# A change to a kernel

A Trainium2 kernel in raw Bass. Each change is traced through the code before it is run; then its result is given, and at the end why.

## The inputs

From the reference program:

~~~python
kernel_name = 'mk_decoder_postln_d4_seqx_r8_5c126a'
~~~

The reference program's inputs, by name, type and shape:

~~~text
x: float32 [8, 128, 128]
ctx_768: float32 [8, 77, 96]
mask_BxS_bf1: bool [8, 128]
mask_BxS2_bf1: bool [8, 77]
L0_attn_Wq: float32 [128, 128]
L0_attn_Wk: float32 [128, 128]
L0_attn_Wv: float32 [128, 128]
L0_xattn_Wq: float32 [128, 1024]
L0_xattn_Wk: float32 [96, 1024]
L0_xattn_Wv: float32 [96, 1024]
L0_xattn_Wo: float32 [1024, 128]
L0_xattn_bo: float32 [128]
L0_ffn_W1: float32 [128, 512]
L0_ffn_b1: float32 [512]
L0_ffn_A1: float32 [3, 128, 8]
L0_ffn_B1: float32 [3, 8, 512]
L0_ffn_R1: float32 [128, 3]
L0_ffn_W2: float32 [512, 128]
L0_ffn_b2: float32 [128]
L0_ffn_A2: float32 [3, 512, 8]
L0_ffn_B2: float32 [3, 8, 128]
L0_ffn_R2: float32 [512, 3]
L1_attn_qkv_w: float32 [384, 128]
L1_attn_qkv_b: float32 [384]
L1_attn_proj_w: float32 [128, 128]
L1_attn_proj_b: float32 [128]
L1_xattn_Wq: float32 [128, 1024]
L1_xattn_Wk: float32 [96, 1024]
L1_xattn_Wv: float32 [96, 1024]
L1_xattn_Wo: float32 [1024, 128]
L1_xattn_bo: float32 [128]
L1_ffn_clip_x: float32 [1]
L1_ffn_clip_down: float32 [1]
L1_ffn_w_gate: float32 [352, 128]
L1_ffn_w_up: float32 [352, 128]
L1_ffn_w_down: float32 [128, 352]
L2_attn_Wq: float32 [128, 128]
L2_attn_Wk: float32 [128, 128]
L2_attn_Wv: float32 [256, 128]
L2_attn_Wg: float32 [256, 128]
L2_attn_Wo: float32 [128, 256]
L2_attn_g_norm_w: float32 [64]
L2_xattn_Wq: float32 [128, 128]
L2_xattn_Wk: float32 [96, 128]
L2_xattn_Wv: float32 [96, 128]
L2_xattn_W_film_in: float32 [128, 256]
L2_xattn_b_film_in: float32 [256]
L2_xattn_W_film_out: float32 [128, 256]
L2_xattn_b_film_out: float32 [256]
L2_xattn_g_norm_in: float32 [128]
L2_xattn_b_norm_in: float32 [128]
L2_xattn_g_norm_out: float32 [128]
L2_xattn_b_norm_out: float32 [128]
L2_xattn_g_ffn: float32 [128]
L2_xattn_b_ffn: float32 [128]
L2_xattn_W1: float32 [128, 512]
L2_xattn_b1: float32 [512]
L2_xattn_W2: float32 [512, 128]
L2_xattn_b2: float32 [128]
L2_xattn_log_dt: float32 [128]
L2_xattn_A_re: float32 [128, 64]
L2_xattn_A_im: float32 [128, 64]
L2_xattn_C_re: float32 [128, 64]
L2_xattn_C_im: float32 [128, 64]
L2_xattn_D_skip: float32 [128]
L2_xattn_mod_gate: float32 []
L2_ffn_Wg: float32 [16, 128]
L2_ffn_We_gate: float32 [16, 64, 128]
L2_ffn_We_up: float32 [16, 64, 128]
L2_ffn_We_down: float32 [16, 128, 64]
L2_ffn_Ws_gate: float32 [256, 128]
L2_ffn_Ws_up: float32 [256, 128]
L2_ffn_Ws_down: float32 [128, 256]
L2_ffn_Wsg: float32 [1, 128]
L3_attn_wq: float32 [128, 128]
L3_attn_wk: float32 [128, 128]
L3_attn_wv: float32 [128, 128]
L3_attn_wo: float32 [128, 128]
L3_xattn_Wq: float32 [128, 512]
L3_xattn_Wk: float32 [96, 512]
L3_xattn_Wv: float32 [96, 512]
L3_xattn_Wo: float32 [512, 128]
L3_xattn_bo: float32 [128]
L3_ffn_W_r: float32 [128, 128]
L3_ffn_W_k: float32 [128, 128]
L3_ffn_W_v: float32 [128, 128]
L3_ffn_mu_r: float32 [128]
L3_ffn_mu_k: float32 [128]
~~~

## The kernel

This version passes the check below. Parts that the changes do not touch are left out, as marked.

~~~python
from contextlib import ExitStack
import concourse.bass as bass
from concourse import mybir
F32 = mybir.dt.float32
ALU = mybir.AluOpType
ACT = mybir.ActivationFunctionType
AX = mybir.AxisListType.X
B, S, D = 8, 128, 128
SK, DC = 77, 96
SLOTS = range(4)
HALVES = B // len(SLOTS)
GH = 8
# ... lines 13 to 33 left out
LATE = {
# ... lines 35 to 38 left out
    "l2x_maskf": (128, 616), "l2x_tmaskf": (128, 8),
    "l2f_wr": (128, 17), "l2f_gate": (128, 1280), "l2f_up": (128, 1280), "l2f_down": (128, 1280),
    "l2f_sel": (17, 1280),
    "l3a_w": (128, 512), "l3a_wv": (128, 128), "l3a_wo": (128, 128), "l3a_cos": (128, 128),
# ... lines 43 to 49 stand in the diff
COL = {n: i for i, n in enumerate([
    "l0x_bo", "l1x_bo", "l3x_bo", "l1a_bp", "clip_x", "clip_down", "g_in", "b_in", "g_ffn", "b_ffn",
    "g_out", "b_out", "b2", "gate", "mu_r", "mu_k", "log_dt", "d_skip"])}
LOAD_ORDER = [
    ["cols", "l0a_w", "ident", "center", "mean", "ones_row"],
    ["l0x_wq", "l0x_wk", "l0x_wv", "l0x_wo"],
    ["l0f_ar1", "l0f_w1", "l0f_b1", "l0f_ar2", "l0f_w2", "l0f_b2"],
# ... lines 57 to 63 stand in the diff
    ["l3x_wq", "l3x_wk", "l3x_wv", "l3x_wo"],
    ["l3f_w"],
]
LOAD_NAMES = ["l0a", "l0x", "l0f", "l1a", "l1x", "l1f", "l2a", "l2x", "l2f", "l3a", "l3x", "l3f"]
LOAD_LAST = ["l2f", "l3a", "l3x", "l3f"]
def st_norm(p):
    return f"pe:{p}cent act:{p}sq pe:{p}var act:{p}lnv act:{p}rstd dve:{p}x".split()
# ... lines 71 to 103 left out
def st_film():
    top = [f"dve:l2x.{n}{r}" for r in range(TOP_K // 8) for n in ("top", "cut")]
    return ["pe:l2x.qk", "pe:l2x.v", "act:l2x.qc", "dve:l2x.kc", "pe:l2x.scores", "dve:l2x.vc", "dve:l2x.scaled",
            "pool:l2x.work", *top, *"""dve:l2x.nmax act:l2x.exp dve:l2x.picked dve:l2x.sum
            dve:l2x.rsum dve:l2x.rmean dve:l2x.probs dve:l2x.mean pe:l2x.meanT act:l2x.meanTc pe:l2x.ct act:l2x.ctc
# ... lines 109 to 115 stand in the diff
    steps = """pe:l2f.route dve:l2f.nmax act:l2f.exp act:l2f.expw dve:l2f.w1 dve:l2f.w dve:l2f.top dve:l2f.two
        dve:l2f.cut dve:l2f.sel dve:l2f.sum dve:l2f.rsum dve:l2f.gates pe:l2f.gT act:l2f.gTc""".split()
    for g in range(5):
        steps += [f"pe:l2f.gu{g}", f"act:l2f.silu{g}", f"dve:l2f.u{g}", f"dve:l2f.hw{g}"]
# ... lines 120 to 129 left out
class Events:
# ... lines 131 to 139 left out
        self.last = {}
    def rank(self, name):
        return self.ranks[name]
    def value(self, eng, n, s):
        return (n + s // 4 * self.total[eng]) * (16 if eng == "sp" else 1)
    def after(self, name, s):
        eng, n = self.where[name]
        return self.sems[eng][s % 4], self.value(eng, n, s)
    def done(self, name, s):
        eng, n = self.where[name]
        assert self.last.get((eng, s), 0) == n - 1, f"{name} is out of order"
        self.last[eng, s] = n
        return self.sems[eng][s % 4], 16 if eng == "sp" else 1
# ... lines 153 to 168 left out
class Memory:
    def __init__(self, nc, ctx):
        def sb(name, shape):
            return ctx.enter_context(nc.sbuf_tensor(name, shape, F32))
# ... lines 173 to 180 left out
        self.toeplitz = self.early[:, :].rearrange("p (d t) -> p d t", d=D)
        self.x_all = sb("x_all", [128, B, S])
        self.ctx_all = sb("ctx_all", [DC, B, SK])
        self.carried = sb("carried", [128, B, 384])
        self.work = sb("work", [128, 4, 3176])
        self.y = HALVES * [sb(f"y{s}", [128, S]) for s in SLOTS]
        self.sq = HALVES * [sb(f"sq{s}", [128, S]) for s in SLOTS]
        self.rstd = HALVES * [sb(f"rstd{s}", [128, S]) for s in SLOTS]
        self.x = [self.x_all[:, b, :] for b in range(B)]
        self.ctx = [self.ctx_all[:, b, :] for b in range(B)]
# ... lines 191 to 203 stand in the diff
        mm, tr = nc.tensor.matmul, nc.tensor.transpose
        V = nc.vector
        G = nc.gpsimd
        ident = W["ident"]
        loaded = {n: ctx.enter_context(nc.semaphore(f"loaded_{n}")) for n in ["inputs", *LOAD_NAMES]}
        count = {n: 16 * len(g) for n, g in zip(LOAD_NAMES, LOAD_ORDER)}
        count["inputs"] = 16 * 2
# ... lines 211 to 217 stand in the diff
        nums = [q.num for v in sems.values() for q in v]
        cleared = range(min(nums), max(nums) + 1)
        assert len(cleared) == len(nums)
        def A(s):
            return M.ps[s][:, 0, :]
        def Bk(s):
            return M.ps[s][:, 1, :]
        def wk(s, a, n, rows=128):
            return M.work[0:rows, s % 4, a:a + n]
        def sm(s, a, n, rows=128):
            return M.small[s][0:rows, a:a + n]
        def bc(ap, shape):
            return ap.broadcast_to(shape)
# ... lines 231 to 240 left out
        def norm_pe(pe, E, s, p, y):
            yield E.rank(p + "cent")
            pe.wait_ge(*E.after(y, s))
            mm(A(s)[:, 0:128], W["center"], M.y[s][:, :], start=True, stop=True).then_inc(*E.done(p + "cent", s))
            yield E.rank(p + "var")
            pe.wait_ge(*E.after(p + "sq", s))
            mm(A(s)[:, 128:256], W["mean"], M.sq[s][:, :], start=True, stop=True).then_inc(*E.done(p + "var", s))
# ... lines 248 to 261 left out
        def l0a_pe(pe, E, s):
# ... lines 263 to 276 left out
            tr(Bk(s)[:, 128:256], wk(s, 384, 128), ident).then_inc(*E.done("l0a.probsT", s))
# ... lines 278 to 281 left out
        def l0a_act(act, E, s):
            yield E.rank("l0a.qkv")
            act.wait_ge(*E.after("l0a.proj", s))
            act_fn(wk(s, 0, 384), A(s)[:, 0:384], ACT.Copy).then_inc(*E.done("l0a.qkv", s))
# ... lines 286 to 291 left out
            act_fn(wk(s, 512, 128), Bk(s)[:, 128:256], ACT.Copy).then_inc(*E.done("l0a.probsTc", s))
        def l0a_dve(dve, E, s):
            yield E.rank("l0a.max")
            dve.wait_ge(*E.after("l0a.logits", s))
            V.tensor_reduce(sm(s, 0, 1), Bk(s)[:, 0:128], AX, ALU.max, negate=True).then_inc(*E.done("l0a.max", s))
# ... lines 297 to 306 left out
        def cross_pe(pe, E, s, p, heads, x):
# ... lines 308 to 356 left out
            pe.wait_ge(*E.after(f"{p}.{heads // GH - 1}.out", s))
# ... lines 358 to 362 left out
        def cross_act(act, E, s, p, heads):
            for g in range(heads // GH):
# ... lines 365 to 367 left out
                act_fn(wk(s, 0, 512), A(s), ACT.Copy).then_inc(*E.done(q + "qc", s))
                yield E.rank(q + "vc")
                act.wait_ge(*E.after(q + "v", s))
                act_fn(wk(s, 1024, 512, SK), A(s)[0:SK, :], ACT.Copy).then_inc(*E.done(q + "vc", s))
# ... lines 372 to 377 left out
                act_fn(wk(s, 0, 512, SK), A(s)[0:SK, :], ACT.Copy).then_inc(*E.done(q + "probsTa", s))
                yield E.rank(q + "out")
                act.wait_ge(*E.after(q + "av", s))
                act_fn(wk(s, 2152 + g * 512, 512), A(s), ACT.Copy).then_inc(*E.done(q + "out", s))
        def cross_dve(dve, E, s, p, heads):
            for g in range(heads // GH):
# ... lines 384 to 391 left out
                V.tensor_reduce(r3(sm(s, 0, GH), 2), scores, AX, ALU.max).then_inc(*E.done(q + "max", s))
# ... lines 393 to 399 left out
                V.tensor_reduce(sm(s, 8, GH), r3(probs, GH), AX, ALU.add).then_inc(*E.done(q + "sum", s))
# ... lines 401 to 418 left out
        def mole_pe(pe, E, s, x):
            if s == 0:
                pe.wait_ge(loaded["l0f"], count["l0f"])
            for k, chunks, at in (("1", 1, 0), ("2", 4, 128)):
# ... lines 423 to 426 left out
                for c in range(chunks):
                    src = M.x[s][:, :] if k == "1" else wk(s, 160 + c * 128, 128)
# ... lines 429 to 432 left out
                tr(Bk(s)[0:25, 256:384], wk(s, 0, 25), ident).then_inc(*E.done(q + "zT", s))
# ... lines 434 to 447 left out
        def mole_act(act, E, s):
            for k in "12":
# ... lines 450 to 457 left out
                act_fn(wk(s, 32, 128, 25), Bk(s)[0:25, 256:384], ACT.Copy).then_inc(*E.done(q + "zTc", s))
# ... lines 459 to 462 left out
        def mole_dve(dve, E, s, x):
            for k in "12":
# ... lines 465 to 469 left out
                V.tensor_reduce(sm(s, 0, 1), gz[:, 24:27], AX, ALU.max, negate=True).then_inc(*E.done(q + "max", s))
# ... lines 471 to 516 left out
        def flow_act(act, E, s):
# ... lines 518 to 532 left out
            act_fn(wk(s, 1152, 256), A(s)[:, 0:256], ACT.Copy).then_inc(*E.done("l1a.kvTc", s))
        def flow_dve(dve, E, s, x):
# ... lines 535 to 542 left out
            V.tensor_reduce(sm(s, 0, 2), r3(wk(s, 0, 256), 2), AX, ALU.add).then_inc(*E.done("l1a.sums", s))
# ... lines 544 to 559 left out
            V.tensor_reduce(sm(s, 4, 2), r3(wk(s, 640, 256), 2), AX, ALU.add).then_inc(*E.done("l1a.sums2", s))
# ... lines 561 to 577 left out
            V.tensor_reduce(sm(s, 8, 1), wk(s, 896, 128), AX, ALU.max, negate=True).then_inc(*E.done("l1a.srcmax", s))
# ... lines 579 to 586 left out
            V.tensor_scalar(sm(s, 10, 1), sm(s, 9, 1), 1.0 / S, None, ALU.mult).then_inc(*E.done("l1a.srcn", s))
# ... lines 588 to 617 left out
        def ffn_up_dve(dve, E, s):
# ... lines 619 to 631 left out
            V.tensor_tensor(M.carried[:, s, :], wk(s, 128, 384), Bk(s)[:, 0:384], ALU.mult).then_inc(*E.done("l1f.h", s))
# ... lines 633 to 658 left out
        def ret_pe(pe, E, s, x):
# ... lines 660 to 668 left out
            mm(Bk(s), M.x[s][:, :], W["l2a_vg"], start=True, stop=True).then_inc(*E.done("l2a.vg", s))
# ... lines 670 to 682 left out
            tr(A(s)[:, 128:256], wk(s, 2432, 128), ident).then_inc(*E.done("l2a.ogT", s))
# ... lines 684 to 688 left out
        def ret_act(act, E, s):
            yield E.rank("l2a.vgc")
            act.wait_ge(*E.after("l2a.vg", s))
            act_fn(wk(s, 768, 512), Bk(s), ACT.Copy).then_inc(*E.done("l2a.vgc", s))
# ... lines 693 to 706 left out
            act_fn(wk(s, 2560, 256), A(s)[:, 0:256], ACT.Copy).then_inc(*E.done("l2a.ogTc", s))
# ... lines 708 to 722 left out
        def ret_dve(dve, E, s, x):
# ... lines 724 to 728 left out
            V.tensor_tensor(wk(s, 1280, 512), A(s), W["l2a_decay"], ALU.mult).then_inc(*E.done("l2a.decayed", s))
            yield E.rank("l2a.ms")
            dve.wait_ge(*E.after("l2a.sq", s))
            V.tensor_reduce(sm(s, 0, 4), r3(wk(s, 1792, 256), 4), AX, ALU.add).then_inc(*E.done("l2a.ms", s))
# ... lines 733 to 744 left out
        def ret_pool(pool, E, s):
# ... lines 746 to 755 left out
            G.tensor_tensor(wk(s, 2048, 256), wk(s, 2048, 256), W["l2a_gn"], ALU.mult).then_inc(*E.done("l2a.gw", s))
        def film_pe(pe, E, s, x):
# ... lines 758 to 762 left out
            mm(A(s)[:, 128:128 + SK], W["l2x_wk"], M.ctx[s][:, :], start=True, stop=True).then_inc(*E.done("l2x.qk", s))
            yield E.rank("l2x.v")
            mm(Bk(s)[0:SK, 0:128], M.ctx[s][:, :], W["l2x_wv"], start=True, stop=True).then_inc(*E.done("l2x.v", s))
# ... lines 766 to 771 left out
            pe.wait_ge(*E.after("l2x.mean", s))
            tr(Bk(s)[0:SK, 128:256], wk(s, 1308, SK), ident).then_inc(*E.done("l2x.meanT", s))
# ... lines 774 to 785 left out
            yield E.rank("l2x.cent")
            mm(Bk(s)[:, 0:128], W["center"], M.x[s][:, :], start=True, stop=True).then_inc(*E.done("l2x.cent", s))
            yield E.rank("l2x.var")
            pe.wait_ge(*E.after("l2x.sq", s))
# ... lines 790 to 796 stand in the diff
            act_fn(wk(s, 0, 128), A(s)[:, 0:128], ACT.Copy).then_inc(*E.done("l2x.qc", s))
            yield E.rank("l2x.exp")
            act.wait_ge(*E.after("l2x.nmax", s))
            for h in range(4):
# ... lines 801 to 804 left out
            act_fn(wk(s, 1385, 128, SK), Bk(s)[0:SK, 128:256], ACT.Copy).then_inc(*E.done("l2x.meanTc", s))
            yield E.rank("l2x.ctc")
            act.wait_ge(*E.after("l2x.ct", s))
            act_fn(wk(s, 1513, 128), Bk(s)[:, 256:384], ACT.Copy).then_inc(*E.done("l2x.ctc", s))
# ... lines 809 to 823 left out
            act.wait_ge(*E.after("l2x.uT", s))
            act_fn(M.carried[:, s, 0:128], A(s)[:, 0:128], ACT.Copy)\
                .then_inc(*E.done("l2x.usave", s))
        def film_dve(dve, E, s):
# ... lines 828 to 839 left out
            V.scalar_tensor_tensor(r3(wk(s, 384, 4 * SK), 4), r3(A(s)[:, 0:4 * SK], 4), 32 ** -0.5,
                                   bc(mask, [128, 4, SK]), ALU.mult, ALU.add).then_inc(*E.done("l2x.scaled", s))
            for r in range(TOP_K // 8):
                yield E.rank(f"l2x.top{r}")
                dve.wait_ge(*E.after("l2x.work" if r == 0 else f"l2x.cut{r - 1}", s))
# ... lines 845 to 863 left out
            V.tensor_reduce(sm(s, 80, 4), r3(wk(s, 1000, 4 * SK), 4), AX, ALU.add).then_inc(*E.done("l2x.sum", s))
# ... lines 865 to 878 left out
            V.tensor_reduce(wk(s, 1308, SK), wk(s, 1000, 4 * SK).rearrange("p (h k) -> p k h", h=4), AX, ALU.add)\
                .then_inc(*E.done("l2x.mean", s))
# ... lines 881 to 885 left out
            V.tensor_scalar(wk(s, 2153, 128), wk(s, 2153, 128), M.col("g_in"), M.col("b_in"), ALU.mult, ALU.add)\
                .then_inc(*E.done("l2x.modm", s))
            yield E.rank("l2x.mod0")
            dve.wait_ge(*E.after("l2x.modm", s))
            dve.wait_ge(*E.after("l2x.filmc", s))
            V.scalar_tensor_tensor(wk(s, 2281, 128), wk(s, 1641, 128), 1.0, wk(s, 2153, 128), ALU.add, ALU.mult)\
# ... lines 892 to 905 stand in the diff
            for j in range(4):
                c = slice(j * 128, j * 128 + 128)
                mm(Bk(s)[:, c], W["l2x_w1"][:, c], wk(s, 640, 128), start=True, stop=False)
                last = mm(Bk(s)[:, c], W["l2x_b1"][:, c], W["ones_row"], start=False, stop=True)
            last.then_inc(*E.done("l2y.w1", s))
            yield E.rank("l2y.w2")
            pe.wait_ge(*E.after("l2y.gelu", s))
# ... lines 913 to 915 left out
            last.then_inc(*E.done("l2y.w2", s))
            yield from norm_pe(pe, E, s, "l2ym.", "l2y.t")
        def film_out_act(act, E, s):
            yield from norm_act(act, E, s, "l2yn.")
            yield E.rank("l2y.gelu")
            act.wait_ge(*E.after("l2y.w1", s))
            act_fn(wk(s, 768, 512), Bk(s), ACT.Gelu).then_inc(*E.done("l2y.gelu", s))
# ... lines 923 to 930 stand in the diff
            V.tensor_tensor(wk(s, 384, 128), wk(s, 384, 128), M.carried[:, s, 256:384], ALU.add)\
                .then_inc(*E.done("l2y.mod", s))
            yield E.rank("l2y.xt")
            dve.wait_ge(*E.after("l2y.mod", s))
            V.tensor_tensor(M.y[s][:, :], wk(s, 384, 128), M.x[s][:, :], ALU.add).then_inc(*E.done("l2y.xt", s))
            yield E.rank("l2yn.x")
            dve.wait_ge(*E.after("l2yn.rstd", s))
            V.tensor_tensor(wk(s, 512, 128), A(s)[:, 0:128], M.rstd[s][:, :], ALU.mult).then_inc(*E.done("l2yn.x", s))
            yield E.rank("l2y.h")
            dve.wait_ge(*E.after("l2yn.x", s))
            V.tensor_scalar(wk(s, 640, 128), wk(s, 512, 128), M.col("g_ffn"), M.col("b_ffn"), ALU.mult, ALU.add)\
                .then_inc(*E.done("l2y.h", s))
            yield E.rank("l2y.t")
            dve.wait_ge(*E.after("l2y.w2", s))
            V.scalar_tensor_tensor(M.y[s][:, :], A(s)[:, 0:128], M.col("b2"), M.y[s][:, :], ALU.add, ALU.add)\
                .then_inc(*E.done("l2y.t", s))
# ... lines 947 to 951 left out
            V.tensor_scalar(wk(s, 512, 128), wk(s, 512, 128), M.col("g_out"), M.col("b_out"), ALU.mult, ALU.add)\
                .then_inc(*E.done("l2y.xg", s))
            yield E.rank("l2y.y")
            dve.wait_ge(*E.after("l2y.xg", s))
            V.tensor_tensor(M.y[s][:, :], wk(s, 512, 128), M.x[s][:, :], ALU.add).then_inc(*E.done("l2y.y", s))
        def moe_pe(pe, E, s, x):
# ... lines 958 to 964 left out
            tr(Bk(s)[0:17, 0:128], sm(s, 44, 17), ident).then_inc(*E.done("l2f.gT", s))
# ... lines 966 to 981 left out
        def moe_act(act, E, s):
# ... lines 983 to 989 left out
            act_fn(wk(s, 0, 128, 17), Bk(s)[0:17, 0:128], ACT.Copy).then_inc(*E.done("l2f.gTc", s))
# ... lines 991 to 994 left out
        def moe_dve(dve, E, s, x):
# ... lines 996 to 1000 left out
            V.tensor_reduce(sm(s, 80, 1), A(s)[:, 0:16], AX, ALU.max, negate=True).then_inc(*E.done("l2f.nmax", s))
# ... lines 1002 to 1022 left out
            V.tensor_reduce(sm(s, 81, 1), sm(s, 44, 16), AX, ALU.add).then_inc(*E.done("l2f.sum", s))
# ... lines 1024 to 1041 left out
        def l3a_pe(pe, E, s, x):
# ... lines 1043 to 1057 left out
            tr(Bk(s)[:, 256:384], wk(s, 896, 128), ident).then_inc(*E.done("l3a.probsT", s))
# ... lines 1059 to 1064 left out
        def l3a_act(act, E, s):
            yield E.rank("l3a.v")
            act.wait_ge(*E.after("l3a.proj", s))
            act_fn(wk(s, 768, 128), Bk(s)[:, 0:128], ACT.Copy).then_inc(*E.done("l3a.v", s))
# ... lines 1069 to 1074 left out
            act_fn(wk(s, 1024, 128), Bk(s)[:, 256:384], ACT.Copy).then_inc(*E.done("l3a.probsTc", s))
            yield E.rank("l3a.out")
            act.wait_ge(*E.after("l3a.av", s))
            act_fn(wk(s, 1152, 128), Bk(s)[:, 384:512], ACT.Copy).then_inc(*E.done("l3a.out", s))
        def l3a_dve(dve, E, s, x):
# ... lines 1080 to 1084 left out
            V.tensor_reduce(sm(s, 0, 1), Bk(s)[:, 128:256], AX, ALU.max).then_inc(*E.done("l3a.max", s))
            yield E.rank("l3a.nmax")
            dve.wait_ge(*E.after("l3a.max", s))
            V.tensor_scalar(sm(s, 1, 1), sm(s, 0, 1), -D ** -0.5, None, ALU.mult).then_inc(*E.done("l3a.nmax", s))
# ... lines 1089 to 1145 left out
        def store_pe(pe, E, s, x):
            yield E.rank("out.T")
            pe.wait_ge(*E.after(x, s))
            tr(A(s)[:, 256:384], M.x[s][:, :], ident).then_inc(*E.done("out.T", s))
        def store_act(act, E, s):
            yield E.rank("out.c")
            act.wait_ge(*E.after("out.T", s))
            act_fn(M.sq[s][:, :], A(s)[:, 256:384], ACT.Copy).then_inc(*E.done("out.c", s))
        def store_sp(sp, E, s):
            yield E.rank("out.stored")
            sp.wait_ge(*E.after("out.c", s))
# ... lines 1157 to 1159 left out
            sp.wait_ge(*E.after("out.stored", s))
        low = sum(c for n, (_, c) in LATE.items() if n.startswith(("l2a", "l2x")))
        T = M.late[:, low:low + sum(LATE[n][1] for g in LOAD_LAST for n in LOAD_ORDER[LOAD_NAMES.index(g)])]
        zpow = T[:, 0:2048].rearrange("p (b c n) -> p b c n", b=16, c=2)
        upow = T[:, 2048:3072].rearrange("p (a c n) -> p a c n", a=8, c=2)
        prod = [T[:, 3072 + 2048 * k:5120 + 2048 * k].rearrange("p (b m) -> p b m", b=16) for k in range(2)]
        q_raw = T[:, 7168:8320]
        T = M.carried[:, :, :].rearrange("p a b -> p (a b)")
# ... lines 1168 to 1174 stand in the diff
            n, clock, pace = [0], [-5.0], [0.5]
            def link(ins):
                n[0] += 1
                ins.then_inc(prep_dve, 1)
                clock[0] += pace[0] if clock[0] >= 0 else 0.01
                stands.append(clock[0])
                yield clock[0]
                dve.wait_ge(prep_dve, n[0])
            yield clock[0]
            tt, ts = V.tensor_tensor, V.tensor_scalar
# ... lines 1185 to 1191 stand in the diff
            yield from link(ts(tmp[:, 2, :], tmp[:, 1, :], 1.0 / TWO_PI, ROUND, ALU.mult, ALU.add))
            yield from link(ts(tmp[:, 2, :], tmp[:, 2, :], ROUND, None, ALU.subtract))
            yield from link(V.scalar_tensor_tensor(tmp[:, 3, :], tmp[:, 2, :], -TWO_PI_HI, tmp[:, 1, :], ALU.mult, ALU.add))
            yield from link(V.scalar_tensor_tensor(tmp[:, 3, :], tmp[:, 2, :], TWO_PI_HI - TWO_PI, tmp[:, 3, :], ALU.mult, ALU.add))
# ... lines 1196 to 1206 left out
            def cmul(out, a, b, m):
# ... lines 1208 to 1212 left out
                yield from link(tt(parts[3], a[1], b[0], ALU.mult))
                tt(out[0], parts[0], parts[1], ALU.subtract)
                yield from link(tt(out[1], parts[2], parts[3], ALU.add))
            def one(v):
# ... lines 1217 to 1228 stand in the diff
            zm = tmp[:, 14:16, :]
            yield from link(ts(zm[:, 0, :], z[:, 0, :], 1.0, None, ALU.subtract))
            yield from link(V.tensor_copy(zm[:, 1, :], z[:, 1, :]))
            yield from cmul(one(tmp[:, 16:18, :]), one(ssm[:, 2:4, :]), one(zm), 1)
            conj = tmp[:, 18:20, :]
            V.tensor_copy(conj[:, 0, :], ssm[:, 0, :])
            ts(conj[:, 1, :], ssm[:, 1, :], -1.0, None, ALU.mult)
            yield from link(tt(tmp[:, 20:22, :], ssm[:, 0:2, :], ssm[:, 0:2, :], ALU.mult))
# ... lines 1237 to 1247 stand in the diff
            yield from link(ts(upow[:, :, 1, :], upow[:, :, 1, :], -1.0, None, ALU.mult))
            marks["upow"] = n[0]
# ... lines 1250 to 1258 stand in the diff
            c = COL["mu_r"]
            ts(M.omu[:, :], W["cols"][:, c:c + 2], -1.0, 1.0, ALU.mult, ALU.add)
            ts(W["l2x_maskf"], M.masks[:, 0:B * SK], 1.0, 1e30, ALU.subtract, ALU.mult)
            yield from link(V.tensor_copy(W["l2x_tmaskf"], M.masks[:, B * SK:]))
# ... lines 1263 to 1281 left out
        def prep_act_steps(act):
            yield -5
            act.wait_ge(loaded["l0a"], count["l0a"])
            act_fn(tmp[:, 39, 0:1], M.col("log_dt"), ACT.Exp).then_inc(prep_act, 1)
            yield -1
            act.wait_ge(prep_dve, marks["angles"])
            act_fn(tmp[:, 5, :], tmp[:, 0, :], ACT.Exp).then_inc(prep_act, 1)
            act_fn(tmp[:, 6, :], tmp[:, 3, :], ACT.Sin).then_inc(prep_act, 1)
            act_fn(tmp[:, 7, :], tmp[:, 4, :], ACT.Sin).then_inc(prep_act, 1)
        def prep_pool_steps(pool):
            for a in range(8):
                yield stands[marks["upow"] + a - 1] - 0.5 * (SUM_PACE if a else 0)
                pool.wait_ge(prep_dve, marks["upow"])
                if a >= 2:
                    pool.wait_ge(prep_dve, marks["upow"] + a - 1)
# ... lines 1297 to 1305 stand in the diff
            ["dve:xmax"])
        with nc.Block() as block:
            @block.vector
            def _(dve):
                def program(s):
                    yield from l0a_dve(dve, E, s)
                    yield from norm_dve(dve, E, s, "n0a.")
                    yield from cross_dve(dve, E, s, "l0x", 16)
                    yield from norm_dve(dve, E, s, "n0x.")
                    yield from mole_dve(dve, E, s, "n0x.x")
                    yield from norm_dve(dve, E, s, "n0f.")
                    yield from flow_dve(dve, E, s, "n0f.x")
                    yield from norm_dve(dve, E, s, "n1a.")
                    yield from cross_dve(dve, E, s, "l1x", 16)
                    yield from norm_dve(dve, E, s, "n1x.")
                    yield E.rank("xmax")
                    dve.wait_ge(*E.after("n1x.x", s))
                    V.tensor_reduce(M.maxima[:, s:s + 1], M.x[s][:, :], AX, ALU.max,
                                    apply_absolute_value=True).then_inc(*E.done("xmax", s))
                E.staggered(dve, program, prep_dve_steps(dve))
            @block.scalar
            def _(act):
                table["exp_ln"] = False
                def program(s):
                    yield from l0a_act(act, E, s)
                    yield from norm_act(act, E, s, "n0a.")
                    yield from cross_act(act, E, s, "l0x", 16)
                    yield from norm_act(act, E, s, "n0x.")
                    yield from mole_act(act, E, s)
                    yield from norm_act(act, E, s, "n0f.")
                    yield from flow_act(act, E, s)
                    yield from norm_act(act, E, s, "n1a.")
                    yield from cross_act(act, E, s, "l1x", 16)
                    yield from norm_act(act, E, s, "n1x.")
                E.staggered(act, program, prep_act_steps(act))
            @block.gpsimd
            def _(pool):
                def program(s):
                    yield from cross_pool(pool, E, s, "l0x", 16)
                    yield from cross_pool(pool, E, s, "l1x", 16)
                E.staggered(pool, program, prep_pool_steps(pool))
            @block.tensor
            def _(pe):
                def program(s):
                    yield from l0a_pe(pe, E, s)
                    yield from norm_pe(pe, E, s, "n0a.", "l0a.y")
                    yield from cross_pe(pe, E, s, "l0x", 16, "n0a.x")
                    yield from norm_pe(pe, E, s, "n0x.", "l0x.y")
                    yield from mole_pe(pe, E, s, "n0x.x")
                    yield from norm_pe(pe, E, s, "n0f.", "l0f.y")
                    yield from flow_pe(pe, E, s, "n0f.x")
                    yield from norm_pe(pe, E, s, "n1a.", "l1a.y")
                    yield from cross_pe(pe, E, s, "l1x", 16, "n1a.x")
                    yield from norm_pe(pe, E, s, "n1x.", "l1x.y")
                E.staggered(pe, program)
            @block.sync
            def _(sp):
                sp.dma_start(ssm, dram["ssm"]).then_inc(ssm_in, 16)
                sp.dma_start(M.x_all[:, :, :], dram["xT"]).then_inc(loaded["inputs"], 16)
                for n, names in zip(LOAD_NAMES, LOAD_ORDER):
                    for w in names if n not in LOAD_LAST else []:
                        sp.dma_start(W[w], dram[w]).then_inc(loaded[n], 16)
                    if n == "l0a":
                        sp.dma_start(M.ctx_all[:, :, :], dram["ctxT"]).then_inc(loaded["inputs"], 16)
                    if n == "l1x":
                        sp.dma_start(M.masks[:, :], dram["masks"]).then_inc(masks_in, 16)
        nc.all_engine_barrier(sems_to_clear=cleared)
        def quant_scale(at, clip, out_at):
            mx, cur = M.maxima, M.small[0]
            dve_step, act_step, pool_step, pe_step = chain
            with nc.Block() as block:
# ... lines 1377 to 1384 stand in the diff
                    if out_at == 16:
                        for v in range(9):
                            last = tr(M.ps[v // 3][:, 0, v % 3 * 128:v % 3 * 128 + 128],
                                      q_raw[:, v * 128:v * 128 + 128], ident)
                        last.then_inc(pe_step, 1)
                @block.scalar
                def _(act):
                    nc.scalar.activation(cur[:, 0:1], M.col(clip), ACT.Exp, scale=-1.0).then_inc(act_step, 1)
                    if out_at == 16:
                        act.wait_ge(pe_step, 1)
                        for k, name in enumerate(("l1f_gateT", "l1f_upT", "l1f_downT")):
                            nc.scalar.activation(W[name], M.ps[k][:, 0, 0:384], ACT.Copy).then_inc(act_step, 1)
                @block.gpsimd
                def _(pool):
                    pool.wait_ge(dve_step, 1)
                    G.partition_all_reduce(cur[:, 2:3], cur[:, 1:2], 128, bass.bass_isa.ReduceOp.max)\
                        .then_inc(pool_step, 1)
                @block.vector
                def _(dve):
                    V.tensor_reduce(cur[:, 1:2], mx[:, at:at + 8], AX, ALU.max).then_inc(dve_step, 1)
                    dve.wait_ge(act_step, 1)
                    V.tensor_scalar(cur[:, 3:4], cur[:, 0:1], 1.0, None, ALU.add).then_inc(dve_step, 1)
                    dve.wait_ge(dve_step, 2)
                    V.reciprocal(cur[:, 4:5], cur[:, 3:4]).then_inc(dve_step, 1)
                    dve.wait_ge(dve_step, 3)
                    dve.wait_ge(pool_step, 1)
                    V.tensor_scalar(mx[:, out_at:out_at + 1], cur[:, 2:3], cur[:, 4:5], 1.0 / QMAX, ALU.mult, ALU.mult)\
                        .then_inc(dve_step, 1)
                    dve.wait_ge(dve_step, 4)
                    V.reciprocal(mx[:, out_at + 1:out_at + 2], mx[:, out_at:out_at + 1]).then_inc(dve_step, 1)
            nc.all_engine_barrier(sems_to_clear=cleared)
        quant_scale(0, "clip_x", 16)
        E = Events(sems, SKEW["B"], st_ffn_up())
        with nc.Block() as block:
            @block.sync
            def _(sp):
                for n in LOAD_LAST:
                    for w in LOAD_ORDER[LOAD_NAMES.index(n)]:
                        sp.dma_start(W[w], dram[w]).then_inc(loaded[n], 16)
            @block.tensor
            def _(pe):
                def program(s):
                    yield from ffn_up_pe(pe, E, s)
                E.staggered(pe, program)
            @block.scalar
            def _(act):
                table["exp_ln"] = False
                def program(s):
                    yield from ffn_up_act(act, E, s)
                E.staggered(act, program)
            @block.vector
            def _(dve):
                def program(s):
                    yield from ffn_up_dve(dve, E, s)
                E.staggered(dve, program)
        nc.all_engine_barrier(sems_to_clear=cleared)
        quant_scale(8, "clip_down", 18)
        E = Events(sems, SKEW["C"], st_ffn_down(), st_norm("n1f."), st_ret(), st_norm("n2a."),
                   st_film())
        with nc.Block() as block:
            @block.tensor
            def _(pe):
                def program(s):
                    yield from ffn_down_pe(pe, E, s)
                    yield from norm_pe(pe, E, s, "n1f.", "l1f.y")
                    yield from ret_pe(pe, E, s, "n1f.x")
                    yield from norm_pe(pe, E, s, "n2a.", "l2a.y")
                    yield from film_pe(pe, E, s, "n2a.x")
                E.staggered(pe, program)
            @block.scalar
            def _(act):
                table["exp_ln"] = False
                def program(s):
                    yield from norm_act(act, E, s, "n1f.")
                    yield from ret_act(act, E, s)
                    yield from norm_act(act, E, s, "n2a.")
                    yield from film_act(act, E, s)
                E.staggered(act, program)
            @block.vector
            def _(dve):
                def program(s):
                    yield from ffn_down_dve(dve, E, s)
                    yield from norm_dve(dve, E, s, "n1f.")
                    yield from ret_dve(dve, E, s, "n1f.x")
                    yield from norm_dve(dve, E, s, "n2a.")
                    yield from film_dve(dve, E, s)
                E.staggered(dve, program)
            @block.gpsimd
            def _(pool):
                def program(s):
                    yield from ret_pool(pool, E, s)
                    yield from film_pool(pool, E, s)
# ... lines 1477 to 1497 stand in the diff
            st_norm("n3a."), st_cross("l3x", 8), st_norm("n3x."), st_mixffn(), st_norm("n3f."), st_store())
        with nc.Block() as block:
            @block.tensor
            def _(pe):
                def program(s):
                    yield from film_out_pe(pe, E, s)
                    yield from norm_pe(pe, E, s, "n2x.", "l2y.y")
                    yield from moe_pe(pe, E, s, "n2x.x")
                    yield from norm_pe(pe, E, s, "n2f.", "l2f.y")
                    yield from l3a_pe(pe, E, s, "n2f.x")
                    yield from norm_pe(pe, E, s, "n3a.", "l3a.y")
                    yield from cross_pe(pe, E, s, "l3x", 8, "n3a.x")
                    yield from norm_pe(pe, E, s, "n3x.", "l3x.y")
                    yield from mixffn_pe(pe, E, s)
                    yield from norm_pe(pe, E, s, "n3f.", "l3f.y")
                    yield from store_pe(pe, E, s, "n3f.x")
                E.staggered(pe, program)
            @block.scalar
            def _(act):
                table["exp_ln"] = False
                def program(s):
                    yield from film_out_act(act, E, s)
                    yield from norm_act(act, E, s, "n2x.")
                    yield from moe_act(act, E, s)
                    yield from norm_act(act, E, s, "n2f.")
                    yield from l3a_act(act, E, s)
                    yield from norm_act(act, E, s, "n3a.")
                    yield from cross_act(act, E, s, "l3x", 8)
                    yield from norm_act(act, E, s, "n3x.")
                    yield from mixffn_act(act, E, s)
                    yield from norm_act(act, E, s, "n3f.")
                    yield from store_act(act, E, s)
                E.staggered(act, program)
            @block.vector
            def _(dve):
                def program(s):
                    yield from film_out_dve(dve, E, s)
                    yield from norm_dve(dve, E, s, "n2x.")
                    yield from moe_dve(dve, E, s, "n2x.x")
                    yield from norm_dve(dve, E, s, "n2f.")
                    yield from l3a_dve(dve, E, s, "n2f.x")
                    yield from norm_dve(dve, E, s, "n3a.")
                    yield from cross_dve(dve, E, s, "l3x", 8)
                    yield from norm_dve(dve, E, s, "n3x.")
                    yield from mixffn_dve(dve, E, s, "n3x.x")
                    yield from norm_dve(dve, E, s, "n3f.")
                E.staggered(dve, program)
            @block.gpsimd
            def _(pool):
                def program(s):
                    yield from rotate_pool(pool, E, s, "l3a.")
                    yield from cross_pool(pool, E, s, "l3x", 8)
                E.staggered(pool, program)
            @block.sync
            def _(sp):
                def program(s):
                    yield from store_sp(sp, E, s)
                E.staggered(sp, program)
        nc.all_engine_barrier(sems_to_clear=cleared)
# ... lines 1557 to 1563 stand in the diff
    ang = (np.arange(S, dtype=f)[None, :] * np.tile(inv, 8)[:, None]).astype(f)
    sign = np.tile(np.repeat(np.array([-1, 1], f), 16), 4)[:, None]
    c["l2a_cos"], c["l2a_sin"] = np.cos(ang), np.sin(ang) * sign
    diff = np.arange(S)[None, :] - np.arange(S)[:, None]
# ... lines 1568 to 1581 left out
def lay_out(np, a):
# ... lines 1583 to 1585 left out
        return np.concatenate(ws, axis=1)
# ... lines 1587 to 1626 left out
    col = {"l0x_bo": "L0_xattn_bo", "l1x_bo": "L1_xattn_bo", "l3x_bo": "L3_xattn_bo", "l1a_bp": "L1_attn_proj_b",
# ... lines 1628 to 1635 left out
def kernel(**inputs):
# ... lines 1637 to 1639 left out
    nc = bacc.Bacc("TRN2", target_bir_lowering=False, num_devices=1)
    arrays = lay_out(np, {k: np.asarray(v) for k, v in inputs.items()})
    arrays.update(constants(np))
    arrays = {k: np.ascontiguousarray(v) for k, v in arrays.items()}
# ... lines 1644 to 1650 stand in the diff
~~~

## The check

Each version is built for the chip and then run in the instruction-level simulator with its race detector on. The run must end, and the outputs must be finite and agree with the reference within bounds. A version can fail by a data race, a semaphore race, a deadlock, NaN or inf, wrong values, a read of memory that it has not written, or a refusal by the build. The simulator fills memory that was never written with NaN and refuses most reads of bytes that still belong to an earlier tile. The race detector takes semaphore waits and drains, with what follows from them, as order. Queue order serves between TensorE's matmuls and transposes, except in the row-tile case below; on another engine it does not order a compute instruction's write after an earlier compute instruction's read, whatever the distance. It also counts as data races, when nothing orders them, two engines on one PSUM bank and 32-partition quadrant, reads included; two matmuls from different row tiles of one tiling mode into one bank and quadrant; and two Pool instructions in which different Q7 cores both read or both write the same 16 partitions, the cores being counted from each operand's start partition. A wait on an engine's compute instruction covers its earlier compute instructions. Most reads of SBUF or PSUM bytes last written under another tensor's name are refused, padding included.

## Change 1, to the kernel above

~~~diff
--- before.py
+++ after.py
@@ -43,7 +43,7 @@
     "l3a_sin": (128, 128),
     "l3x_wq": (128, 512), "l3x_wk": (96, 512), "l3x_wv": (96, 512), "l3x_wo": (128, 512),
     "l3f_w": (128, 384),
-    "ident": (128, 128), "anti": (128, 128), "center": (128, 128), "mean": (128, 128),
+    "ident": (128, 128), "center": (128, 128), "mean": (128, 128),
     "ones_row": (1, 128), "cols": (128, 24), "heads": (128, 4), "l1f_downT": (128, 384),
 }
 ON_CHIP = {"l1f_gateT", "l1f_upT", "l1f_downT", "l2x_maskf", "l2x_tmaskf"}
@@ -57,7 +57,7 @@
     ["l1a_w", "l1a_wp", "l1a_brow", "l1a_block"],
     ["l1x_wq", "l1x_wk", "l1x_wv", "l1x_wo"],
     ["l1f_gate", "l1f_up", "l1f_down"],
-    ["heads", "anti", "l2a_w", "l2a_vg", "l2a_wo", "l2a_cos", "l2a_sin", "l2a_decay", "l2a_gn"],
+    ["heads", "l2a_w", "l2a_vg", "l2a_wo", "l2a_cos", "l2a_sin", "l2a_decay", "l2a_gn"],
     ["l2x_wq", "l2x_wk", "l2x_wv", "l2x_film", "l2x_filmb", "l2x_w1", "l2x_b1", "l2x_w2"],
     ["l2f_wr", "l2f_gate", "l2f_up", "l2f_down", "l2f_sel"],
     ["l3a_w", "l3a_wv", "l3a_wo", "l3a_cos", "l3a_sin"],
@@ -109,7 +109,7 @@
             pe:l2x.film act:l2x.filmc pe:l2x.cent act:l2x.sq pe:l2x.var act:l2x.lnv act:l2x.rstd
             dve:l2x.x1 dve:l2x.modm dve:l2x.mod0 dve:l2x.mod pe:l2x.uT act:l2x.usave""".split()]
 def st_film_out():
-    return """pe:l2y.yT dve:l2y.modm dve:l2y.mod dve:l2y.xt""".split() + st_norm("l2yn.") \
+    return """dve:l2y.modm dve:l2y.mod dve:l2y.xt""".split() + st_norm("l2yn.") \
         + "dve:l2y.h pe:l2y.w1 act:l2y.gelu pe:l2y.w2 dve:l2y.t".split() + st_norm("l2ym.") \
         + ["dve:l2y.xg", "dve:l2y.y"]
 def st_moe():
@@ -191,13 +191,13 @@
         self.small = HALVES * [sb(f"small{s}", [128, 96]) for s in SLOTS]
         self.eps = sb("eps", [128, 4])
         self.maxima = sb("maxima", [128, 2 * B + 16])
-        self.krev = sb("krev", [128, 256])
+        self.taps = sb("taps", [128, 256])
         self.omu = sb("omu", [128, 2])
         self.masks = ctx.enter_context(nc.sbuf_tensor("masks", [128, B * SK + B], mybir.dt.uint8))
         self.ps = HALVES * [ctx.enter_context(nc.psum_tensor(f"ps{s}", [128, 2, 512], F32)) for s in SLOTS]
     def col(self, name):
         return self.w["cols"][:, COL[name]:COL[name] + 1]
-def build(nc, dram, out, krev_dram):
+def build(nc, dram, out, taps_dram):
     with ExitStack() as ctx:
         M = Memory(nc, ctx)
         W = M.w
@@ -211,7 +211,8 @@
         ssm_in = ctx.enter_context(nc.semaphore("ssm_in"))
         masks_in = ctx.enter_context(nc.semaphore("masks_in"))
         prep_dve, prep_act, prep_pool = (ctx.enter_context(nc.semaphore(f"prep_{e}")) for e in ("dve", "act", "pool"))
-        krev_stored = ctx.enter_context(nc.semaphore("krev_stored"))
+        taps_stored = ctx.enter_context(nc.semaphore("taps_stored"))
+        y_back = ctx.enter_context(nc.semaphore("y_back"))
         toeplitz_loaded = ctx.enter_context(nc.semaphore("toeplitz_loaded"))
         sems = {e: [ctx.enter_context(nc.semaphore(f"{e}_done{s}")) for s in SLOTS]
                 for e in ("pe", "act", "dve", "pool", "sp")}
@@ -790,7 +791,7 @@
             mm(Bk(s)[:, 128:256], W["mean"], M.sq[s][:, :], start=True, stop=True).then_inc(*E.done("l2x.var", s))
             yield E.rank("l2x.uT")
             pe.wait_ge(*E.after("l2x.mod", s))
-            tr(A(s)[:, 0:128], wk(s, 2281, 128), ident).then_inc(*E.done("l2x.uT", s))
+            tr(A(s)[:, 0:128], wk(s, 2409, 128), ident).then_inc(*E.done("l2x.uT", s))
         def film_act(act, E, s):
             yield E.rank("l2x.qc")
             act.wait_ge(*E.after("l2x.qk", s))
@@ -892,14 +893,13 @@
                 .then_inc(*E.done("l2x.mod0", s))
             yield E.rank("l2x.mod")
             dve.wait_ge(*E.after("l2x.mod0", s))
-            V.tensor_tensor(wk(s, 2281, 128), wk(s, 2281, 128), wk(s, 1769, 128), ALU.add).then_inc(*E.done("l2x.mod", s))
+            V.tensor_tensor(wk(s, 2409, 128)[:, ::-1], wk(s, 2281, 128), wk(s, 1769, 128), ALU.add)\
+                .then_inc(*E.done("l2x.mod", s))
         def film_pool(pool, E, s):
             yield E.rank("l2x.work")
             pool.wait_ge(*E.after("l2x.scaled", s))
             G.tensor_copy(wk(s, 692, 4 * SK), wk(s, 384, 4 * SK)).then_inc(*E.done("l2x.work", s))
         def film_out_pe(pe, E, s):
-            yield E.rank("l2y.yT")
-            mm(A(s)[:, 0:128], M.carried[:, s, 0:128], W["anti"], start=True, stop=True).then_inc(*E.done("l2y.yT", s))
             yield from norm_pe(pe, E, s, "l2yn.", "l2y.xt")
             yield E.rank("l2y.w1")
             pe.wait_ge(*E.after("l2y.h", s))
@@ -923,8 +923,8 @@
             yield from norm_act(act, E, s, "l2ym.")
         def film_out_dve(dve, E, s):
             yield E.rank("l2y.modm")
-            dve.wait_ge(*E.after("l2y.yT", s))
-            V.scalar_tensor_tensor(wk(s, 384, 128), M.carried[:, s, 128:256], 1.0, A(s)[:, 0:128], ALU.add, ALU.mult)\
+            V.scalar_tensor_tensor(wk(s, 384, 128), M.carried[:, s, 128:256], 1.0, M.carried[:, s, 0:128],
+                                   ALU.add, ALU.mult)\
                 .then_inc(*E.done("l2y.modm", s))
             yield E.rank("l2y.mod")
             dve.wait_ge(*E.after("l2y.modm", s))
@@ -1168,7 +1168,7 @@
         ssm = T[:, 0:256].rearrange("p (v n) -> p v n", v=4)
         tmp = T[:, 256:256 + 2560].rearrange("p (v n) -> p v n", n=64)
         chain = [sems[e][0] for e in ("dve", "act", "pool", "pe")]
-        START, SUM_PACE = 4, 8
+        START, SUM_PACE = 10, 8
         marks = {}
         stands = []
         def prep_dve_steps(dve):
@@ -1185,7 +1185,7 @@
             V.memset(M.eps[:, 0:1], LN_EPS)
             V.memset(M.eps[:, 2:3], -FLOW_EPS)
             V.memset(M.eps[:, 3:4], 0.0)
-            yield from link(V.memset(M.krev[:, 128:256], 0.0))
+            yield from link(V.memset(M.taps[:, 0:127], 0.0))
             dve.wait_ge(ssm_in, 16)
             dve.wait_ge(prep_act, 1)
             yield from link(ts(tmp[:, 0:2, :], ssm[:, 0:2, :], tmp[:, 39, 0:1], None, ALU.mult))
@@ -1217,12 +1217,12 @@
                 return v[:, 0:1, :], v[:, 1:2, :]
             def many(v, m):
                 return tuple(bc(q, [128, m, 64]) for q in one(v))
-            V.memset(zpow[:, 15, 0, :], 1.0)
-            yield from link(V.memset(zpow[:, 15, 1, :], 0.0))
+            V.memset(zpow[:, 0, 0, :], 1.0)
+            yield from link(V.memset(zpow[:, 0, 1, :], 0.0))
             base, spare = z, tmp[:, 10:12, :]
             for m in (1, 2, 4, 8):
-                old = zpow[:, 16 - m:16, :, :]
-                new = zpow[:, 16 - 2 * m:16 - m, :, :]
+                old = zpow[:, 0:m, :, :]
+                new = zpow[:, m:2 * m, :, :]
                 yield from cmul((new[:, :, 0, :], new[:, :, 1, :]), (old[:, :, 0, :], old[:, :, 1, :]), many(base, m), m)
                 yield from cmul(one(spare), one(base), one(base), 1)
                 base, spare = spare, (base if m > 1 else tmp[:, 12:14, :])
@@ -1237,11 +1237,11 @@
             yield from cmul(one(tmp[:, 22:24, :]), one(tmp[:, 16:18, :]), one(conj), 1)
             yield from link(tt(tmp[:, 24, :], tmp[:, 20, :], tmp[:, 21, :], ALU.add))
             yield from link(V.reciprocal(tmp[:, 24, :], tmp[:, 24, :]))
-            yield from link(V.scalar_tensor_tensor(upow[:, 7, :, :], tmp[:, 22:24, :], 2.0, bc(tmp[:, 24:25, :], [128, 2, 64]),
+            yield from link(V.scalar_tensor_tensor(upow[:, 0, :, :], tmp[:, 22:24, :], 2.0, bc(tmp[:, 24:25, :], [128, 2, 64]),
                                         ALU.mult, ALU.mult))
             for m in (1, 2, 4):
-                old = upow[:, 8 - m:8, :, :]
-                new = upow[:, 8 - 2 * m:8 - m, :, :]
+                old = upow[:, 0:m, :, :]
+                new = upow[:, m:2 * m, :, :]
                 yield from cmul((new[:, :, 0, :], new[:, :, 1, :]), (old[:, :, 0, :], old[:, :, 1, :]), many(base, m), m)
                 yield from cmul(one(spare), one(base), one(base), 1)
                 base, spare = spare, base
@@ -1250,9 +1250,9 @@
             pace[0] = SUM_PACE
             for a in range(8):
                 dve.wait_ge(prep_pool, a + 1)
-                yield from link(V.tensor_reduce(M.krev[:, 16 * a:16 * a + 16], prod[a % 2], AX, ALU.add))
-            yield from link(tt(M.krev[:, 127:128], M.krev[:, 127:128], M.col("d_skip"), ALU.add))
-            marks["krev"] = n[0]
+                yield from link(V.tensor_reduce(M.taps[:, 127 + 16 * a:143 + 16 * a], prod[a % 2], AX, ALU.add))
+            yield from link(tt(M.taps[:, 127:128], M.taps[:, 127:128], M.col("d_skip"), ALU.add))
+            marks["taps"] = n[0]
             pace[0] = 1
             yield clock[0] + 1
             dve.wait_ge(masks_in, 16)
@@ -1297,9 +1297,9 @@
                 u = upow[:, a, :, :].rearrange("p c n -> p (c n)").rearrange("p (a m) -> p a m", a=1)
                 G.tensor_tensor(prod[a % 2], zpow[:, :, :, :].rearrange("p b c n -> p b (c n)"),
                                 bc(u, [128, 16, 128]), ALU.mult).then_inc(prep_pool, 1)
-            yield stands[marks["krev"] - 1]
-            pool.wait_ge(prep_dve, marks["krev"])
-            pool.dma_start(krev_dram, M.krev[:, :]).then_inc(krev_stored, 16)
+            yield stands[marks["taps"] - 1]
+            pool.wait_ge(prep_dve, marks["taps"])
+            pool.dma_start(taps_dram, M.taps[:, :]).then_inc(taps_stored, 16)
         E = Events(sems, SKEW["A"],
             st_l0a(), st_norm("n0a."), st_cross("l0x", 16), st_norm("n0x."), st_mole(),
             st_norm("n0f."), st_flow(), st_norm("n1a."), st_cross("l1x", 16), st_norm("n1x."),
@@ -1377,8 +1377,8 @@
                 @block.sync
                 def _(sp):
                     if out_at == 18:
-                        sp.wait_ge(krev_stored, 16)
-                        src = bass.AP(krev_dram.tensor, 0, [[1, 128], [256, 128], [1, 128]])
+                        sp.wait_ge(taps_stored, 16)
+                        src = bass.AP(taps_dram.tensor, 0, [[1, 128], [256, 128], [1, 128]])
                         sp.dma_start(M.toeplitz, src).then_inc(toeplitz_loaded, 16)
                 @block.tensor
                 def _(pe):
@@ -1477,21 +1477,38 @@
                 E.staggered(pool, program)
         nc.all_engine_barrier(sems_to_clear=cleared)
         dve_step, act_step, pool_step, pe_step = chain
+        y_rows = M.work[:, :, :].rearrange("p a b -> p (a b)")[:, 0:32 * S]
         with nc.Block() as block:
             @block.tensor
             def _(pe):
                 pe.wait_ge(toeplitz_loaded, 16)
-                for bank in range(2):
-                    for d in range(64 * bank, 64 * bank + 64):
-                        last = mm(M.ps[0][:, bank, d % 64 * B:d % 64 * B + B], M.toeplitz[:, d, :],
-                                  M.carried[:, :, d], start=True, stop=True)
+                for bank in range(8):
+                    for j in range(4):
+                        for g in range(4):
+                            d = 32 * g + 4 * bank + j
+                            u = M.carried[:, :, d].rearrange("p (r b) -> p r b", r=1)
+                            last = mm(M.ps[bank // 2][32 * g:32 * g + 32, bank % 2, j * 128:j * 128 + 128],
+                                      bc(u, [128, 4, B]), M.toeplitz[:, d, :], start=True, stop=True)
                     last.then_inc(pe_step, 1)
             @block.vector
             def _(dve):
-                for bank in range(2):
+                for bank in range(0, 8, 2):
                     dve.wait_ge(pe_step, bank + 1)
-                    V.tensor_copy(M.carried[:, :, 64 * bank:64 * bank + 64],
-                                  M.ps[0][:, bank, :].rearrange("p (d b) -> p b d", b=B)).then_inc(dve_step, 1)
+                    V.tensor_copy(y_rows[:, bank * 512:bank * 512 + 512], M.ps[bank // 2][:, 0, :]).then_inc(dve_step, 1)
+            @block.scalar
+            def _(act):
+                for bank in range(1, 8, 2):
+                    act.wait_ge(pe_step, bank + 1)
+                    nc.scalar.activation(y_rows[:, bank * 512:bank * 512 + 512], M.ps[bank // 2][:, 1, :], ACT.Copy)\
+                        .then_inc(act_step, 1)
+            @block.sync
+            def _(sp):
+                sp.wait_ge(dve_step, 4)
+                sp.wait_ge(act_step, 4)
+                for g in range(4):
+                    sp.dma_start(M.carried[32 * g:32 * g + 32, :, 0:S].rearrange("d b t -> b d t"),
+                                 y_rows[32 * g:32 * g + B, :].rearrange("b (d t) -> b d t", d=32)).then_inc(y_back, 16)
+                sp.wait_ge(y_back, 16 * 4)
         nc.all_engine_barrier(sems_to_clear=cleared)
         E = Events(sems, SKEW["E"],
             st_film_out(), st_norm("n2x."), st_moe(), st_norm("n2f."), st_l3a(),
@@ -1557,7 +1574,7 @@
 def constants(np):
     f = np.float32
     eye = np.eye(128, dtype=f)
-    c = {"ident": eye, "anti": eye[::-1], "center": eye - f(1 / 128), "mean": np.full((128, 128), 1 / 128, f),
+    c = {"ident": eye, "center": eye - f(1 / 128), "mean": np.full((128, 128), 1 / 128, f),
          "ones_row": np.ones((1, 128), f), "heads": np.kron(np.eye(4, dtype=f), np.ones((32, 1), f)),
          "l1a_block": np.kron(np.eye(16, dtype=f), np.ones((8, 8), f))}
     inv = (1.0 / 10000.0 ** (np.arange(0, 32, 2, dtype=f) / f(32))).astype(f)
@@ -1644,7 +1661,7 @@
     dram = {k: nc.dram_tensor("in_" + k, v.shape, mybir.dt.from_np(v.dtype), kind="ExternalInput").ap()
             for k, v in arrays.items()}
     out = nc.dram_tensor("out", (B, S, D), F32, kind="ExternalOutput").ap()
-    krev_dram = nc.dram_tensor("krev_by_row", (128, 256), F32, kind="Internal").ap()
-    build(nc, dram, out, krev_dram)
+    taps_dram = nc.dram_tensor("kernel_by_row", (128, 256), F32, kind="Internal").ap()
+    build(nc, dram, out, taps_dram)
     r = run(nc, [{"in_" + k: v for k, v in arrays.items()}], core_ids=[0])
     return r.results[0]["out"]
~~~

### Trace

1. Hunks in order.
   - `anti` leaves the weight table, `LOAD_ORDER` and `constants`.
   - `pe:l2y.yT` leaves the step list and `film_out_pe`.
   - SBUF `krev` becomes `taps` [128, 256], and the DRAM tensor is renamed.
   - Semaphore `y_back` is added.
   - `l2x.mod` writes work columns 2409:2537 reversed, and `l2x.uT` reads them.
   - `l2y.modm` reads `M.carried[:, s, 0:128]` instead of PSUM.
   - `START` goes from 4 to 10.
   - The memset, `zpow`, `upow` and the tap reductions change from descending to ascending.
   - The taps DMA and the Toeplitz source are renamed.
   - The convolution block now uses 8 PSUM banks, ACT copies and four SBUF-to-SBUF DMAs.

2. Is the convolution index right? `l2x.mod` writes time t at column 127-t. The transpose puts it on partition p = 127-tau. The source `[[1, 128], [256, 128], [1, 128]]` gives toeplitz[p, d, t] = taps[d, p+t] = taps[d, 127+t-tau]. Taps from 127 up hold k[0], k[1] and so on, and 0:127 hold zero. For t < tau the index is below 127, so the term is zero. `d_skip` is added at column 127, which is k[0]. The mathematics is causal and correct.

3. Are the powers ascending? `zpow[:, 0]` is 1.
   - m=1 writes index 1 from index 0 times z.
   - m=2 writes 2:4 from 0:2.
   - m=8 writes 8:16 from 0:8.

   `upow` starts at index 0; m=1, 2, 4 fill 1, 2:4 and 4:8. Product a with b gives lag 16a+b, which is written at column 127+16a+b. That agrees with step 2.

4. Which columns of `M.taps` are written? The memset is `M.taps[:, 0:127]`, columns 0 to 126. The reductions go to `M.taps[:, 127 + 16 * a:143 + 16 * a]`:
   - a=0 gives 127 to 142.
   - a=3 gives 175 to 190.
   - a=7 gives 239 to 254.

   `d_skip` rewrites 127. The total is 127 + 128 = 255 columns, but the tensor has 256, so column 255 has no writer. The old version covered 0:128 by reductions and 128:256 by memset, so every column was written. The name `taps` is new, so no unchanged left-out line can write it, and `sb("taps", ...)` is an allocation of its own.

5. Does anything read column 255? `pool.dma_start(taps_dram, M.taps[:, :])` moves all 256 columns of each partition. It waits on `marks["taps"]`, which orders the written columns but cannot supply the missing one. The Toeplitz load reaches only p+t = 254, so the bad element never enters a value. The read by the store itself still touches 128 never-written words (512 bytes), in phase A, for certain.

6. Matmul shapes: the stationary operand is u broadcast to [128, 4, 8], giving M = 32; the moving operand is 128 columns. The output is [32, 128] at partitions 32g. K=128 uses all rows, so there is one row tile, and column tiles differ by quadrant.
   - bank 0, j 0, g 0 handles d=0.
   - bank 3, j 1, g 2 handles d=77.
   - bank 7, j 3, g 3 handles d=127.

   The four j pieces per bank and quadrant are disjoint 128-column ranges with no accumulation, so the bits cleared by `start=True` harm nothing. All 32 output rows are written, so the copies read initialised PSUM.

7. Could the copies collide with the matmuls? DVE takes banks 0, 2, 4, 6 and ACT takes 1, 3, 5, 7, each after `pe_step` reaches bank+1. The Trainium skill's TensorE page states that matmuls complete in program order, so the last increment covers its bank. PE never returns to that bank. `y_rows` takes 4096 of the 12704 work columns, and the barrier precedes it.

8. Semaphores: SP waits for 4 DVE and 4 ACT increments, which are exactly the ones issued. ACT's fourth follows `pe_step` 8, so PE's reads of `carried` are finished before the DMAs write it. Four DMAs give 64, and the only wait is for 64, so sharing `y_back` is harmless. It is allocated before `sems`, which keeps the `cleared` range contiguous.

9. Is the return DMA addressed properly? The destination is `M.carried[32 * g:32 * g + 32, :, 0:S].rearrange("d b t -> b d t")`, whose dim 0 is b and whose dim 1 steps partitions. The Trainium skill's DMA page says that DGE takes partitions from dim 0 alone, so a later partition step mis-addresses, and that neuron-cc rejects only the plain transposed form. This is a real second fault candidate: a refusal at build, or misplaced data. Whether this build makes that test is not shown. Source column d*128+t matches (4*bank+j)*128+t, so under flat reading the values are right.

10. `l2x.mod` now reads and writes different columns. `[:, ::-1]` is a step of -1 on the free dimension, which fits a signed element step. `uT` waits on `l2x.mod`. Left-out film lines could use 2409:2537, but no printed one does.

11. With `yT` gone, `l2y.modm` has no wait of its own. For s below 4, the block barrier and `sp.wait_ge(y_back, 16 * 4)` order the DMA data. For s+4, DVE has already passed `n3f.x` of s, whose rstd wait reaches back through the layer's readers of that work slot. No other printed step waits for `l2y.yT`. The rules in `staggered` are left out.

12. Weighing. Step 4 with step 5 gives a read of never-written SBUF on every schedule, in the first phase. Step 9 would come sooner only if the build tests the pattern; otherwise its effect appears much later. Some chance remains that the simulator tolerates a DMA copying the unused word. The forecast is a refusal at the taps store for column 255.

Verdict before the run: it reads memory that it has not written, or goes out of bounds (chance of passing: 22 in 100).

### Result

The version was refused by the build.

~~~text
AssertionError: matmul: the stationary operand (lhsT) lowers to [[3072, 128], [0, 4], [384, 8]], which must be a [K, M] pattern with exactly one free dimension (got 3 dims including the partition dim); slice or rearrange lhsT so its free dims merge (the compiler back end: "RHS AP can only have one free dimension")
  line 1665, in kernel: build(nc, dram, out, taps_dram)
  line 1482, in build: @block.tensor
  line 1490, in _: last = mm(M.ps[bank // 2][32 * g:32 * g + 32, bank % 2, j * 128:j * 128 + 128],
~~~

## Trying a fix

The build refuses the stationary operand of the convolution matmul. `M.carried[:, :, d]` steps 384 over eight batches, and `bc(u, [128, 4, B])` puts a dimension of step 0, count 4 before it. `[0, 4], [384, 8]` cannot merge, while lhsT may have one free dimension. Step 6 counted M = 32 but missed this. The repair needs a single step: eight batch columns suffice, as the return DMA reads only rows 32g to 32g+7. The copies then name those rows. A materialised repetition would cost extra copies. Two further faults are mended: column 255 of `taps` (steps 4 and 5), and the return DMA whose SBUF destination steps partitions in dim 1 (step 9), now carried through DRAM.

~~~diff
--- before.py
+++ after.py
@@ -1186,5 +1186,5 @@
             V.memset(M.eps[:, 2:3], -FLOW_EPS)
             V.memset(M.eps[:, 3:4], 0.0)
-            yield from link(V.memset(M.taps[:, 0:127], 0.0))
+            yield from link(V.memset(M.taps[:, :], 0.0))
             dve.wait_ge(ssm_in, 16)
             dve.wait_ge(prep_act, 1)
@@ -1479,4 +1479,5 @@
         dve_step, act_step, pool_step, pe_step = chain
         y_rows = M.work[:, :, :].rearrange("p a b -> p (a b)")[:, 0:32 * S]
+        y_dram = nc.dram_tensor("y_by_row", (B, D, S), F32, kind="Internal").ap()
         with nc.Block() as block:
             @block.tensor
@@ -1487,7 +1488,6 @@
                         for g in range(4):
                             d = 32 * g + 4 * bank + j
-                            u = M.carried[:, :, d].rearrange("p (r b) -> p r b", r=1)
-                            last = mm(M.ps[bank // 2][32 * g:32 * g + 32, bank % 2, j * 128:j * 128 + 128],
-                                      bc(u, [128, 4, B]), M.toeplitz[:, d, :], start=True, stop=True)
+                            last = mm(M.ps[bank // 2][32 * g:32 * g + B, bank % 2, j * 128:j * 128 + 128],
+                                      M.carried[:, :, d], M.toeplitz[:, d, :], start=True, stop=True)
                     last.then_inc(pe_step, 1)
             @block.vector
@@ -1495,11 +1495,17 @@
                 for bank in range(0, 8, 2):
                     dve.wait_ge(pe_step, bank + 1)
-                    V.tensor_copy(y_rows[:, bank * 512:bank * 512 + 512], M.ps[bank // 2][:, 0, :]).then_inc(dve_step, 1)
+                    for g in range(4):
+                        rows = slice(32 * g, 32 * g + B)
+                        last = V.tensor_copy(y_rows[rows, bank * 512:bank * 512 + 512], M.ps[bank // 2][rows, 0, :])
+                    last.then_inc(dve_step, 1)
             @block.scalar
             def _(act):
                 for bank in range(1, 8, 2):
                     act.wait_ge(pe_step, bank + 1)
-                    nc.scalar.activation(y_rows[:, bank * 512:bank * 512 + 512], M.ps[bank // 2][:, 1, :], ACT.Copy)\
-                        .then_inc(act_step, 1)
+                    for g in range(4):
+                        rows = slice(32 * g, 32 * g + B)
+                        last = nc.scalar.activation(y_rows[rows, bank * 512:bank * 512 + 512],
+                                                    M.ps[bank // 2][rows, 1, :], ACT.Copy)
+                    last.then_inc(act_step, 1)
             @block.sync
             def _(sp):
@@ -1507,7 +1513,9 @@
                 sp.wait_ge(act_step, 4)
                 for g in range(4):
-                    sp.dma_start(M.carried[32 * g:32 * g + 32, :, 0:S].rearrange("d b t -> b d t"),
+                    sp.dma_start(y_dram[:, 32 * g:32 * g + 32, :],
                                  y_rows[32 * g:32 * g + B, :].rearrange("b (d t) -> b d t", d=32)).then_inc(y_back, 16)
                 sp.wait_ge(y_back, 16 * 4)
+                sp.dma_start(M.carried[:, :, 0:S], y_dram.rearrange("b d t -> d b t")).then_inc(y_back, 16)
+                sp.wait_ge(y_back, 16 * 5)
         nc.all_engine_barrier(sems_to_clear=cleared)
         E = Events(sems, SKEW["E"],
~~~

The operand becomes 128 partitions by one run of eight at step 384, which the message allows. The last copy of each bank carries the increment, so both counts stay 4. `y_back` reaches 64 before the load and 80 after it. The full memset precedes the tap reductions by the link waits. Remaining risks are the tile position of an eight-row output at partition 96 and the left-out lines behind the removed `l2y.yT`; a pass seems more likely than not. Chance of passing: 73 in 100.

The patched version passed the check.

The pass confirms that a stationary operand with one free dimension is taken; the patched version was not run on a chip. The patch cures the fault. It gives up the direct SBUF-to-SBUF return, which becomes a DRAM round trip with a second wait, and the filled 32-row blocks. The two further mendings rest on reading the code and on the rule of step 9: no run reached either fault or tested its hunk alone. For column 255, storing 255 columns would also serve.

## Why change 1 failed

The deciding rule comes from the message: a stationary operand may have only one free dimension. A zero-step repeat outside a strided run cannot merge with it.

Before the change, the stationary operand was `M.toeplitz[:, d, :]`, one run of 128 at step 1, and `M.carried[:, :, d]` was the moving one. The build refused the changed version, so no program of it exists.

The trace in hindsight. Step 6 went wrong. It read `bc(u, [128, 4, B])` and concluded "giving M = 32", checking the product 4 × 8 and never the steps, which the printed slice and the broadcast give. Its later statements on tiles and quadrants rested on an operand that the build does not take.

Step 12 ranked a run-time read first and considered a build refusal only for the return DMA. The matmul operand, also new, needed the same question.

Steps 4 and 5 counted correctly: 127 + 128 = 255 columns written of 256, all 256 stored. That read was never reached, so its result is not run; the patched version has not got it, because the memset now covers all of `M.taps`. The partition step in a later dimension that step 9 suspected is absent too: the patched version returns the rows through `y_dram`, with partitions leading on the SBUF side. How the build or simulator would treat the old form is not run.

To carry over. When a change gives a matmul a new stationary operand, sliced, broadcast or rearranged, write out its [step, count] pairs and check that the free ones merge into a single dimension; the element product alone does not show it.
